# A change to a kernel

A Trainium2 kernel in Tile for eight cores. Each change is traced through the code before it is run; then its result is given, and at the end why.

## The inputs

From the reference program:

~~~python
kernel_name = 'mk_adj_preln_d1_adj_512_c73bf2'
_drawn_inputs = setup_float32
def setup_float32(seed: int = 0):
    np.random.seed(seed)
    _w = jnp.asarray
    def _rec_inputs():
        import jax
        import jax.numpy as jnp
        _gk = jax.random.key(0)
        x = -0.0002928 + 1 * jax.random.normal(jax.random.fold_in(_gk, 1), (16, 1024, 512), jnp.float32)
        _w = (1.0 + jnp.arange(1024, dtype=jnp.float32)) ** -0.5
        _w = _w / _w.mean()
        _pij = jnp.clip(0.0078125 * _w[:, None] * _w[None, :], 0.0, 1.0)
        _a = jax.random.uniform(jax.random.fold_in(_gk, 2), (1024, 1024)) < _pij
        _a = jnp.logical_or(_a, jnp.eye(1024, dtype=bool))
        _af = _a.astype(jnp.float32)
        adj = _af
        return x, adj
    x, adj = _rec_inputs()
    def _L0_gnn_setup():
        import jax, jax.numpy as jnp
        import numpy as np
        B, N, D = (4, 2048, 512)
        H, HD = (8, 64)
        key = jax.random.key(0)
        ks = jax.random.split(key, 6)
        x = jax.random.normal(ks[0], (B, N, D), dtype=jnp.float32)
        adj = (jax.random.uniform(ks[1], (N, N)) < 0.1).astype(jnp.float32)
        adj = jnp.maximum(adj, jnp.eye(N, dtype=jnp.float32))
        s = 0.02
        Wq = jax.random.normal(ks[2], (D, H * HD), dtype=jnp.float32) * s
        Wk = jax.random.normal(ks[3], (D, H * HD), dtype=jnp.float32) * s
        Wv = jax.random.normal(ks[4], (D, H * HD), dtype=jnp.float32) * s
        bq = jnp.zeros((H * HD,), dtype=jnp.float32)
        bk = jnp.zeros((H * HD,), dtype=jnp.float32)
        bv = jnp.zeros((H * HD,), dtype=jnp.float32)
        return {'x': x, 'adj': adj, 'Wq': Wq, 'bq': bq, 'Wk': Wk, 'bk': bk, 'Wv': Wv, 'bv': bv}
    _L0_gnn_all = _L0_gnn_setup()
    _L0_gnn_in = {k: v for k, v in _L0_gnn_all.items() if k in ('Wq', 'bq', 'Wk', 'bk', 'Wv', 'bv', )}
    del _L0_gnn_all
    return {
        "x": x,
        "adj": adj,
        "L0_gnn_Wq": _L0_gnn_in["Wq"],
        "L0_gnn_bq": _L0_gnn_in["bq"],
        "L0_gnn_Wk": _L0_gnn_in["Wk"],
        "L0_gnn_bk": _L0_gnn_in["bk"],
        "L0_gnn_Wv": _L0_gnn_in["Wv"],
        "L0_gnn_bv": _L0_gnn_in["bv"],
    }
def setup_float32(seed=0):
    import zlib
    import numpy as np
    out = dict(_drawn_inputs(seed))
    spreads = {'L0_gnn_bq': (0.0, 0.8), 'L0_gnn_bk': (0.0, 0.8), 'L0_gnn_bv': (0.0, 0.1)}
    factors = {'L0_gnn_Wq': 7.476, 'L0_gnn_Wk': 6.99}
    for name, (base, spread) in spreads.items():
        noise = np.random.default_rng([zlib.crc32(name.encode()), seed]).standard_normal(out[name].shape)
        drawn = base * np.exp(spread * noise) if base else spread * noise
        out[name] = jnp.asarray(drawn.astype(out[name].dtype))
    for name, factor in factors.items():
        out[name] = (out[name] * factor).astype(out[name].dtype)
    return out
def setup_inputs():
    return {k: jnp.asarray(v).astype(jnp.bfloat16) for k, v in setup_float32(0).items()}
~~~

## The kernel

This version passes the check below.

~~~python
import concourse.bass as bass
import concourse.tile as tile
from concourse import mybir
from concourse.masks import make_identity
from concourse.libnrt import PhysicalAddress, get_dma_mask_from_physical, logical_to_physical_core_id
ACT = mybir.ActivationFunctionType
ALU = mybir.AluOpType
BF = mybir.dt.bfloat16
F32 = mybir.dt.float32
ET = mybir.EngineType
def input_shard_spec():
    return {}
def kernel(tc, ins, outs):
    nc = tc.nc
    x, adj = ins["x"], ins["adj"]
    wq, wk, wv = ins["L0_gnn_Wq"], ins["L0_gnn_Wk"], ins["L0_gnn_Wv"]
    bq, bk, bv = ins["L0_gnn_bq"], ins["L0_gnn_bk"], ins["L0_gnn_bv"]
    out = outs[0]
    units = [(b, qh, hp) for b in range(2) for hp in range(4) for qh in range(2)]
    pieces = [
        (3, 0, range(0, 8), 0, 256),
        (7, 0, range(0, 8), 256, 256),
        (11, 1, range(0, 8), 0, 256),
        (12, 1, range(0, 4), 256, 128),
        (13, 1, range(4, 8), 256, 128),
        (14, 1, range(0, 4), 384, 128),
        (15, 1, range(4, 8), 384, 128),
    ]
    npieces = len(pieces)
    place, opens = {}, set()
    for u, (b, qh, hp) in enumerate(units):
        for c, (last, pb, ts, c0, cn) in enumerate(pieces):
            if pb == b and qh * 4 in ts and c0 <= hp * 128 < c0 + cn:
                if c not in [p[0] for p in place.values()]:
                    opens.add(u)
                r0 = qh * 4 - ts[0]
                place[u] = (c, slice(r0, r0 + 4), slice(hp * 128 - c0, hp * 128 - c0 + 128))
    with (
        tc.sbuf_pool(name="const", bufs=1) as cp,
        tc.sbuf_pool(name="work", bufs=1) as wp,
        tc.psum_pool(name="ps", bufs=1) as pp,
    ):
        lands = [
            nc.dram_tensor(f"land{c}", [8, 128, len(ts) * cn], BF, kind="Internal")[:]
            for c, (_, _, ts, _, cn) in enumerate(pieces)
        ]
        xs = cp.tile([128, 16, 512], BF, name="xs")
        wq_s = cp.tile([128, 4, 512], BF, name="wq_s")
        wk_s = cp.tile([128, 4, 512], BF, name="wk_s")
        wv_s = cp.tile([128, 4, 512], BF, name="wv_s")
        bqk = cp.tile([128, 2, 4], BF, name="bqk")
        bv_s = cp.tile([128, 512], BF, name="bv_s")
        ident = cp.tile([128, 128], BF, name="ident")
        neghalf = cp.tile([128, 4], F32, name="neghalf")
        bqk32 = cp.tile([128, 2, 4], F32, name="bqk32")
        hT = [cp.tile([128, 8, 4, 128], BF, name=f"hT{b}") for b in range(2)]
        hn1 = cp.tile([128, 8, 512], BF, name="hn1")
        QT = [cp.tile([128, 4, 1024], BF, name=f"QT{b}") for b in range(2)]
        KT = [cp.tile([128, 4, 1024], BF, name=f"KT{b}") for b in range(2)]
        V = [cp.tile([128, 8, 8, 65], BF, name=f"V{b}") for b in range(2)]
        maskT = cp.tile([128, 8, 1024], BF, name="maskT")
        rec_all = cp.tile([128, 16, 2, 4], F32, name="rec_all")
        mv = cp.tile([128, 16, 2], F32, name="mv")
        rstd = cp.tile([128, 16], F32, name="rstd")
        pid = nc.sync.partition_id()
        xv = x.rearrange("b (t p) d -> p (b t) d", p=128)[:, bass.ds(pid * 16, 16), :]
        wqv = wq.rearrange("(k p) n -> p k n", p=128)
        nc.scalar.dma_start(out=wq_s[:, 0:2, :], in_=wqv[:, 0:2, :])
        for t in range(4):
            nc.sync.dma_start(out=xs[:, t, :], in_=xv[:, t, :])
        nc.scalar.dma_start(out=wq_s[:, 2:4, :], in_=wqv[:, 2:4, :])
        nc.sync.dma_start(out=wk_s[:], in_=wk.rearrange("(k p) n -> p k n", p=128))
        nc.sync.dma_start(out=xs[:, 4:6, :], in_=xv[:, 4:6, :])
        nc.sync.dma_start(out=xs[:, 6:8, :], in_=xv[:, 6:8, :])
        nc.sync.dma_start(out=wv_s[:], in_=wv.rearrange("(k p) n -> p k n", p=128))
        nc.sync.dma_start_transpose(out=maskT[:, :, 0:512], in_=adj[0:512, :])
        nc.sync.dma_start_transpose(out=maskT[:, :, 512:1024], in_=adj[512:1024, :])
        for t in range(8, 16, 4):
            nc.sync.dma_start(out=xs[:, t : t + 4, :], in_=xv[:, t : t + 4, :])
        warm = cp.tile([128, 512], BF, name="warm")
        nc.vector.memset(warm[:], 0.0)
        with tc.manual_schedule(engines={ET.Pool}):
            make_identity(nc, ident[:])
            nc.gpsimd.memset(neghalf[:], -0.5)
            with nc.allow_non_contiguous_dma("bias"):
                nc.gpsimd.dma_start(out=bqk[:, 0, :], in_=bq.rearrange("(h p) -> p h", p=128))
                nc.gpsimd.dma_start(out=bqk[:, 1, :], in_=bk.rearrange("(h p) -> p h", p=128))
        def ln_stats(ts):
            sts = []
            for n, t in enumerate(ts):
                st = wp.tile([128, 6], F32, name="st", bufs=4)
                sts.append(st)
                nc.vector.bn_stats(out=st[:], in_=xs[:, t, :])
                if n:
                    nc.vector.bn_aggr(out=mv[:, t - 1, :], in_=sts[n - 1][:])
            nc.vector.bn_aggr(out=mv[:, ts[-1], :], in_=sts[-1][:])
        def ln_rstd(ts):
            r, n = rstd[:, ts[0] : ts[-1] + 1], len(ts)
            nc.gpsimd.tensor_scalar(
                out=r, in0=mv[:, ts[0] : ts[-1] + 1, 1], scalar1=1e-5, scalar2=1.0, op0=ALU.add, op1=ALU.mult
            )
            nc.gpsimd.tensor_tensor(out=r, in0=r, in1=neghalf[:, :n], op=ALU.pow)
        def psum(tag, shape, dt):
            return pp.tile(shape, dt, name="f_" + tag, tag=tag, bufs=3 if tag == "S" else 1)
        def ln_norm(t, hn):
            nc.vector.tensor_scalar(
                out=hn, in0=xs[:, t, :], scalar1=mv[:, t, 0:1], scalar2=rstd[:, t : t + 1],
                op0=ALU.subtract, op1=ALU.mult,
            )
        def ln_tile(tag, t, eng=1):
            hn = wp.tile([128, 512], BF, name="hn", bufs=4)
            ln_norm(t, hn[:])
            ln_turn(tag, t, hn, eng)
        def ln_turn(tag, t, hn, eng):
            ps = psum(tag, [128, 4, 128], BF)
            for d in range(4):
                nc.tensor.transpose(ps[:, d, :], hn[:, d * 128 : (d + 1) * 128], ident[:])
            relu(hT[0][:, t, :, :], ps[:], eng)
        def relu(dst, src, eng):
            if eng:
                nc.scalar.activation(dst, src, ACT.Relu)
            else:
                nc.vector.tensor_scalar(out=dst, in0=src, scalar1=0.0, scalar2=None, op0=ALU.max)
        def qk_tile(ps, which, t):
            w = wq_s if which == 0 else wk_s
            for d in range(4):
                nc.tensor.matmul(
                    ps[:, t * 128 : (t + 1) * 128], lhsT=w[:, d, 0:128], rhs=hT[0][:, t, d, :],
                    start=(t == 0 and d == 0), stop=(t == 3 and d == 3), skip_group_check=True,
                )
        def mask_ne(half, k0, n):
            m = maskT[:, k0 : k0 + n, half * 512 : (half + 1) * 512]
            nc.vector.tensor_scalar(out=m, in0=m, scalar1=0.0, scalar2=None, op0=ALU.not_equal)
        def bias_residual(t):
            nc.gpsimd.tensor_tensor(out=xs[:, t, :], in0=xs[:, t, :], in1=bv_s[:], op=ALU.add)
        def f_qk(tag, b, which, hp, half, eng=0):
            w = wq_s if which == 0 else wk_s
            ps = psum(tag, [128, 512], F32)
            for d in range(4):
                nc.tensor.matmul(
                    ps[:], lhsT=w[:, d, hp * 128 : (hp + 1) * 128], rhs=hT[b][:, 4 * half : 4 * half + 4, d, :],
                    start=(d == 0), stop=(d == 3),
                )
            qk_out(ps, b, which, hp, half, eng)
        def qk_out(ps, b, which, hp, half, eng):
            dsl = (QT[b] if which == 0 else KT[b])[:, hp, half * 512 : (half + 1) * 512]
            if eng:
                nc.scalar.activation(dsl, ps[:], ACT.Identity, bias=bqk32[:, which, hp : hp + 1])
            else:
                nc.vector.tensor_scalar(
                    out=dsl, in0=ps[:], scalar1=bqk32[:, which, hp : hp + 1], scalar2=None, op0=ALU.add
                )
        def f_v(tag, b, kt, eng=0):
            ps = psum(tag, [128, 512], F32)
            for d in range(4):
                nc.tensor.matmul(
                    ps[:], lhsT=hT[b][:, kt, d, :], rhs=wv_s[:, d, :], start=(d == 0), stop=(d == 3),
                )
            src = ps[:].rearrange("p (h d) -> p h d", h=8)
            if eng:
                nc.scalar.activation(V[b][:, kt, :, 0:64], src, ACT.Copy)
            else:
                nc.vector.tensor_copy(V[b][:, kt, :, 0:64], src)
        P, pvt = {}, {}
        def s_step(g):
            u, i = divmod(g, 4)
            b, qh, hp = units[u]
            Pt = wp.tile([128, 2, 2, 512], BF, name="P", bufs=11)
            P[(u, i)] = Pt
            for r in range(2):
                kt = 2 * i + r
                ps = psum("S", [128, 2, 512], F32)
                for j in range(2):
                    nc.tensor.matmul(
                        ps[:, j, :],
                        lhsT=KT[b][64 * j : 64 * j + 64, hp, kt * 128 : (kt + 1) * 128],
                        rhs=QT[b][64 * j : 64 * j + 64, hp, qh * 512 : (qh + 1) * 512],
                        start=True, stop=True,
                    )
                nc.scalar.activation(Pt[:, r, :, :], ps[:], ACT.Exp, scale=0.125)
        def mask_step(g, split=False):
            u, i = divmod(g, 4)
            b, qh, hp = units[u]
            Pt = P[(u, i)]
            for r0, n in ((0, 1), (1, 1)) if split else ((0, 2),):
                m = maskT[:, 2 * i + r0 : 2 * i + r0 + n, qh * 512 : (qh + 1) * 512]
                nc.vector.tensor_tensor(
                    out=Pt[:, r0 : r0 + n], in0=Pt[:, r0 : r0 + n],
                    in1=m.unsqueeze(2).broadcast_to([128, n, 2, 512]), op=ALU.mult,
                )
        def pv_mms(u, j, kts, tag):
            b, qh, hp = units[u]
            if 0 in kts:
                pvt[(u, j)] = psum(tag, [128, 4, 65], F32)
            pv = pvt[(u, j)]
            for kt in kts:
                Pt = P[(u, kt // 2)]
                for qt in range(4):
                    nc.tensor.matmul(
                        pv[:, qt, :], lhsT=Pt[:, kt % 2, j, qt * 128 : (qt + 1) * 128],
                        rhs=V[b][:, kt, 2 * hp + j, :],
                        start=(kt == 0 and qt == 0), stop=(kt == 7 and qt == 3), skip_group_check=True,
                    )
        tmps, stages = {}, {}
        def epilogue(u, j):
            b, qh, hp = units[u]
            pv = pvt[(u, j)]
            if j == 0:
                tmps[u] = wp.tile([128, 4, 128], BF, name="tmp", bufs=2)
            tmp = tmps[u]
            rec = rec_all[:, u, j, :]
            nc.vector.reciprocal(out=rec, in_=pv[:, :, 64])
            nc.vector.tensor_tensor(
                out=tmp[:, :, 64 * j : 64 * j + 64], in0=pv[:, :, 0:64],
                in1=rec.unsqueeze(2).broadcast_to([128, 4, 64]), op=ALU.mult,
            )
            if j == 1:
                t0 = qh * 4
                c, rows, cols = place[u]
                if u in opens:
                    _, _, ts, _, cn = pieces[c]
                    stages[c] = wp.tile([128, len(ts), cn], BF, name=f"stg{cn}", bufs=2)
                eng = nc.vector if u == 15 else nc.gpsimd
                eng.tensor_tensor(
                    out=stages[c][:, rows, cols], in0=tmp[:],
                    in1=xs[:, b * 8 + t0 : b * 8 + t0 + 4, hp * 128 : (hp + 1) * 128], op=ALU.add,
                )
                if u == pieces[c][0]:
                    send(c)
        outv = out.rearrange("(r b) (t p) d -> p r b t d", b=2, p=128)
        def engines8(ps, pd):
            mask = get_dma_mask_from_physical(ps, pd)
            picked = [e for e in range(16) if mask >> e & 1][-8:]
            return sum(1 << e for e in picked)
        def send(c):
            _, b, ts, c0, cn = pieces[c]
            n = len(ts)
            rows, cols = slice(ts[0], ts[-1] + 1), slice(c0, c0 + cn)
            for arm in tc.SwitchCoreId([ET.Pool, ET.SP]):
                rank = arm.logical % 8
                if rank == 0:
                    if c == 0:
                        cc.wait_entry_barrier(synchronizes=lands)
                    nc.sync.dma_start(out=outv[:, 0, b, rows, cols], in_=stages[c][:])
                    cc.wait_inc(cc.sems[c], 56, acquire=[lands[c]])
                    for r in range(1, 8):
                        nc.sync.dma_start(
                            out=outv[:, r, b, rows, cols], in_=lands[c][r].rearrange("p (t d) -> p t d", t=n)
                        )
                else:
                    dst = logical_to_physical_core_id(arm.logical - rank, arm.node_id_4, trn_type="TRN2")
                    pa = PhysicalAddress.from_phys(dst, node_id=arm.node_id_4)
                    cc.remote_dma(
                        lands[c][rank], stages[c][:].rearrange("p t d -> p (t d)"), remote_sem=cc.sems[c],
                        pid=pa.pnc, routing_id=pa.rid, dma_engine_mask=engines8(arm.pa.phys, dst),
                    )
        D = 6
        G = 64
        pre = {g: [] for g in range(G + D + 1)}
        post = {g: [] for g in range(G + D + 1)}
        def qk(b, which, hp, half, eng=None):
            return lambda tag: f_qk(tag, b, which, hp, half, eng=1 - which if eng is None else eng)
        def vv(b, kt, eng=0):
            return lambda tag: f_v(tag, b, kt, eng)
        pre[2], post[2] = [qk(0, 0, 0, 1, 1)], [vv(0, 4, 1)]
        pre[3], post[3] = [vv(0, 5, 1)], [vv(0, 6, 0)]
        pre[4] = [vv(0, 7, 1)]
        pre[5] = [qk(0, 1, 1, 0, 1)]
        pre[6] = [qk(0, 0, 1, 0, 1)]
        queue = [qk(0, 1, 1, 1), qk(0, 0, 1, 1)]
        for hp in (2, 3):
            queue += [qk(0, 1, hp, 0), qk(0, 0, hp, 0), qk(0, 1, hp, 1), qk(0, 0, hp, 1)]
        queue += [qk(1, 1, 0, 0), qk(1, 0, 0, 0), qk(1, 1, 0, 1)] + [vv(1, k) for k in range(4)]
        queue += [qk(1, 0, 0, 1)] + [vv(1, k) for k in range(4, 8)]
        queue += [qk(1, 1, 1, 0), qk(1, 0, 1, 0)]
        n1 = len(queue)
        for n, f in enumerate(queue):
            pre[7 + n * 32 // n1].append(f)
        queue = [qk(1, 1, 1, 1), qk(1, 0, 1, 1)]
        for hp in (2, 3):
            queue += [qk(1, 1, hp, 0), qk(1, 0, hp, 0), qk(1, 1, hp, 1), qk(1, 0, hp, 1)]
        for n, f in enumerate(queue):
            pre[40 + 2 * n].append(f)
        with tc.manual_schedule(engines={ET.PE, ET.Activation, ET.DVE, ET.Pool}):
            wps = psum("F", [128, 512], F32)
            for n in range(24):
                nc.tensor.matmul(wps[:], lhsT=warm[:, 0:128], rhs=warm[:], start=True, stop=True)
            ln_stats([0, 1])
            ln_stats([2, 3])
            ln_rstd([0, 1])
            nc.gpsimd.tensor_copy(bqk32[:], bqk[:])
            ln_rstd([2, 3])
            nc.gpsimd.dma_start(out=bv_s[:], in_=bv.rearrange("(o n) -> o n", o=1).broadcast_to([128, 512]))
            qps = psum("F", [128, 512], F32)
            kps = psum("PV", [128, 512], F32)
            for t in range(4):
                ln_tile("S", t, eng=int(t != 2))
                if t:
                    qk_tile(qps, 0, t - 1)
                    qk_tile(kps, 1, t - 1)
            qk_tile(qps, 0, 3)
            qk_tile(kps, 1, 3)
            ln_stats([4, 5])
            ln_rstd([4, 5])
            for b in range(2):
                nc.gpsimd.memset(V[b][:, :, :, 64:65], 1.0)
            qk_out(kps, 0, 1, 0, 0, 0)
            qk_out(qps, 0, 0, 0, 0, 1)
            cc = None
            for g in range(G + D):
                if g < G:
                    s_step(g)
                if g == 0:
                    f_v("F", 0, 0, 1)
                    hns = []
                    for t in range(4, 8):
                        hns.append(wp.tile([128, 512], BF, name="hn", bufs=4))
                    ln_norm(4, hns[0][:])
                    ln_norm(5, hns[1][:])
                    ln_stats([6, 7])
                    ln_rstd([6, 7])
                    f_v("PV", 0, 1, 0)
                if g == 1:
                    ln_turn("F", 4, hns[0], 0)
                    ln_turn("PV", 5, hns[1], 0)
                    ln_norm(6, hns[2][:])
                    ln_norm(7, hns[3][:])
                    f_v("F", 0, 2, 1)
                    f_v("PV", 0, 3, 1)
                    ln_turn("F", 6, hns[2], 0)
                    ln_turn("PV", 7, hns[3], 1)
                    f_qk("F", 0, 1, 0, 1, eng=0)
                    mask_ne(0, 0, 8)
                for n, f in enumerate(pre[g]):
                    f("F")
                if 1 <= g <= G:
                    mask_step(g - 1)
                if g >= D:
                    u, i = divmod(g - D, 4)
                    j, half = divmod(i, 2)
                    pv_mms(u, j, range(4 * half, 4 * half + 4), "PV")
                    if half == 1:
                        epilogue(u, j)
                for n, f in enumerate(post[g]):
                    f("PV" if g < D else "F")
                if g == 2:
                    for t in range(8):
                        bias_residual(t)
                if g == 4:
                    mask_ne(1, 0, 8)
                if g in (7, 9, 11, 13):
                    ln_stats([g + 1, g + 2])
                    ln_rstd([g + 1, g + 2])
                if g in (9, 11, 13, 15):
                    ln_norm(g - 1, hn1[:, g - 9, :])
                    ln_norm(g, hn1[:, g - 8, :])
                if g in (12, 16):
                    t0 = g - 12
                    h2 = hn1[:, t0 : t0 + 4, :].rearrange("p t d -> p (t d)")
                    nc.vector.tensor_scalar(out=h2, in0=h2, scalar1=0.0, scalar2=None, op0=ALU.max)
                    nc.sync.dma_start_transpose(
                        out=hT[1][:, t0 : t0 + 4, :, :].rearrange("p t d q -> p (t d) q"), in_=h2
                    )
                if 16 <= g < 24:
                    bias_residual(g - 8)
                if g == 17:
                    ctx = tc.collective(replica_groups=[list(range(8))], shared_outs=lands, sems=npieces)
                    cc = ctx.__enter__()
        ctx.__exit__(None, None, None)
~~~

## The check

Each version is built for the chip and then run in the instruction-level simulator with its race detector on. The run must end, and the outputs must be finite and agree with the reference within bounds. A version can fail by a data race, a semaphore race, a deadlock, NaN or inf, wrong values, a read of memory that it has not written, or a refusal by the build. The simulator fills memory that was never written with NaN and refuses most reads of bytes that still belong to an earlier tile. Tile gives a tile its slot at its first write; tiles of one tag take their slots in the order in which the code first writes them, while other ready work may be reordered; a deadlock over slots is found when the kernel is built.

## Change 1, to the kernel above

~~~diff
--- before.py
+++ after.py
@@ -16,15 +16,15 @@
     wq, wk, wv = ins["L0_gnn_Wq"], ins["L0_gnn_Wk"], ins["L0_gnn_Wv"]
     bq, bk, bv = ins["L0_gnn_bq"], ins["L0_gnn_bk"], ins["L0_gnn_bv"]
     out = outs[0]
-    units = [(b, qh, hp) for b in range(2) for hp in range(4) for qh in range(2)]
+    units = [(0, qh, hp) for hp in range(4) for qh in range(2)]
+    units += [(1, qh, 2 * hh + i) for hh in range(2) for qh in range(2) for i in range(2)]
     pieces = [
         (3, 0, range(0, 8), 0, 256),
         (7, 0, range(0, 8), 256, 256),
-        (11, 1, range(0, 8), 0, 256),
-        (12, 1, range(0, 4), 256, 128),
-        (13, 1, range(4, 8), 256, 128),
-        (14, 1, range(0, 4), 384, 128),
-        (15, 1, range(4, 8), 384, 128),
+        (9, 1, range(0, 4), 0, 256),
+        (11, 1, range(4, 8), 0, 256),
+        (13, 1, range(0, 4), 256, 256),
+        (15, 1, range(4, 8), 256, 256),
     ]
     npieces = len(pieces)
     place, opens = {}, set()
@@ -141,6 +141,8 @@
                     ps[:], lhsT=w[:, d, hp * 128 : (hp + 1) * 128], rhs=hT[b][:, 4 * half : 4 * half + 4, d, :],
                     start=(d == 0), stop=(d == 3),
                 )
+                if d == 1:
+                    yield
             qk_out(ps, b, which, hp, half, eng)
         def qk_out(ps, b, which, hp, half, eng):
             dsl = (QT[b] if which == 0 else KT[b])[:, hp, half * 512 : (half + 1) * 512]
@@ -156,6 +158,8 @@
                 nc.tensor.matmul(
                     ps[:], lhsT=hT[b][:, kt, d, :], rhs=wv_s[:, d, :], start=(d == 0), stop=(d == 3),
                 )
+                if d == 1:
+                    yield
             src = ps[:].rearrange("p (h d) -> p h d", h=8)
             if eng:
                 nc.scalar.activation(V[b][:, kt, :, 0:64], src, ACT.Copy)
@@ -165,7 +169,7 @@
         def s_step(g):
             u, i = divmod(g, 4)
             b, qh, hp = units[u]
-            Pt = wp.tile([128, 2, 2, 512], BF, name="P", bufs=11)
+            Pt = wp.tile([128, 2, 2, 512], BF, name="P", bufs=13)
             P[(u, i)] = Pt
             for r in range(2):
                 kt = 2 * i + r
@@ -219,7 +223,7 @@
                 c, rows, cols = place[u]
                 if u in opens:
                     _, _, ts, _, cn = pieces[c]
-                    stages[c] = wp.tile([128, len(ts), cn], BF, name=f"stg{cn}", bufs=2)
+                    stages[c] = wp.tile([128, len(ts), cn], BF, name=f"stg{len(ts)}", bufs=2)
                 eng = nc.vector if u == 15 else nc.gpsimd
                 eng.tensor_tensor(
                     out=stages[c][:, rows, cols], in0=tmp[:],
@@ -254,36 +258,75 @@
                         lands[c][rank], stages[c][:].rearrange("p t d -> p (t d)"), remote_sem=cc.sems[c],
                         pid=pa.pnc, routing_id=pa.rid, dma_engine_mask=engines8(arm.pa.phys, dst),
                     )
-        D = 6
         G = 64
-        pre = {g: [] for g in range(G + D + 1)}
-        post = {g: [] for g in range(G + D + 1)}
-        def qk(b, which, hp, half, eng=None):
-            return lambda tag: f_qk(tag, b, which, hp, half, eng=1 - which if eng is None else eng)
-        def vv(b, kt, eng=0):
-            return lambda tag: f_v(tag, b, kt, eng)
-        pre[2], post[2] = [qk(0, 0, 0, 1, 1)], [vv(0, 4, 1)]
-        pre[3], post[3] = [vv(0, 5, 1)], [vv(0, 6, 0)]
-        pre[4] = [vv(0, 7, 1)]
-        pre[5] = [qk(0, 1, 1, 0, 1)]
-        pre[6] = [qk(0, 0, 1, 0, 1)]
-        queue = [qk(0, 1, 1, 1), qk(0, 0, 1, 1)]
-        for hp in (2, 3):
-            queue += [qk(0, 1, hp, 0), qk(0, 0, hp, 0), qk(0, 1, hp, 1), qk(0, 0, hp, 1)]
-        queue += [qk(1, 1, 0, 0), qk(1, 0, 0, 0), qk(1, 1, 0, 1)] + [vv(1, k) for k in range(4)]
-        queue += [qk(1, 0, 0, 1)] + [vv(1, k) for k in range(4, 8)]
-        queue += [qk(1, 1, 1, 0), qk(1, 0, 1, 0)]
-        n1 = len(queue)
-        for n, f in enumerate(queue):
-            pre[7 + n * 32 // n1].append(f)
-        queue = [qk(1, 1, 1, 1), qk(1, 0, 1, 1)]
-        for hp in (2, 3):
-            queue += [qk(1, 1, hp, 0), qk(1, 0, hp, 0), qk(1, 1, hp, 1), qk(1, 0, hp, 1)]
-        for n, f in enumerate(queue):
-            pre[40 + 2 * n].append(f)
+        proj = []
+        for u, (b, qh, hp) in enumerate(units):
+            prev = units[:u]
+            if (b, qh, hp) != (0, 0, 0):
+                proj.append((4 * u - 1, f_qk, b, 0, hp, qh))
+            if not any(p[0] == b and p[2] == hp for p in prev):
+                if (b, hp) != (0, 0):
+                    proj.append((4 * u - 1, f_qk, b, 1, hp, 0))
+                    proj.append((4 * u + 1, f_qk, b, 1, hp, 1))
+        for b in range(2):
+            for kt in range(2 if b == 0 else 0, 8):
+                proj.append((32 * b + 7.5 + (0.7 if kt > 3 else 0), f_v, b, kt))
+        proj.sort(key=lambda p: p[0])
+        gate = {}
+        for n, p in enumerate(proj):
+            if p[1] is f_v:
+                for s0 in (0, 1):
+                    if s0 == 1 or p[3] < 4:
+                        gate[32 * p[2] + s0] = n
+        rate = 2.4
+        plan = {g: [] for g in range(G + 1)}
+        nf, npv, done = 0, 0, 0.0
+        for g in range(2, G):
+            budget = rate * (g - 1)
+            while done + 0.5 <= budget:
+                u, i = divmod(npv, 4)
+                ready = g >= 4 * u + (1 if i % 2 == 0 else 3) + 3 and (npv not in gate or nf >= 2 * gate[npv] + 2)
+                due_pv = npv + 9
+                due_f = proj[nf // 2][0] - 1 if nf < 2 * len(proj) else 1000
+                if ready and (due_pv <= due_f or nf >= 2 * len(proj)) or (ready and due_f > g + 12):
+                    plan[g].append(("pv", npv))
+                    npv += 1
+                elif nf < 2 * len(proj):
+                    plan[g].append(("f", nf))
+                    nf += 1
+                else:
+                    break
+                done += 1
+        late = list(range(npv, G))
+        nproj = [0]
+        active = [None]
+        def do_fill(n):
+            _, fn, *args = proj[n // 2]
+            if n % 2 == 0:
+                nproj[0] += 1
+                active[0] = fn("F", *args, int(nproj[0] % 3 == 0))
+                next(active[0])
+            else:
+                for _ in active[0]:
+                    pass
+        def do_pv(n):
+            u, i = divmod(n, 4)
+            j, half = divmod(i, 2)
+            pv_mms(u, j, range(4 * half, 4 * half + 4), "PV")
+            if half == 1:
+                epilogue(u, j)
+        def whole(gen):
+            for _ in gen:
+                pass
+        def bn(t):
+            st = wp.tile([128, 6], F32, name="st", bufs=4)
+            nc.vector.bn_stats(out=st[:], in_=xs[:, t, :])
+            return st
+        def aggr(t, st):
+            nc.vector.bn_aggr(out=mv[:, t, :], in_=st[:])
         with tc.manual_schedule(engines={ET.PE, ET.Activation, ET.DVE, ET.Pool}):
             wps = psum("F", [128, 512], F32)
-            for n in range(24):
+            for n in range(26):
                 nc.tensor.matmul(wps[:], lhsT=warm[:, 0:128], rhs=warm[:], start=True, stop=True)
             ln_stats([0, 1])
             ln_stats([2, 3])
@@ -291,58 +334,66 @@
             nc.gpsimd.tensor_copy(bqk32[:], bqk[:])
             ln_rstd([2, 3])
             nc.gpsimd.dma_start(out=bv_s[:], in_=bv.rearrange("(o n) -> o n", o=1).broadcast_to([128, 512]))
+            hns = [wp.tile([128, 512], BF, name="hn", bufs=8) for t in range(8)]
+            for t in range(4):
+                ln_norm(t, hns[t][:])
             qps = psum("F", [128, 512], F32)
             kps = psum("PV", [128, 512], F32)
             for t in range(4):
-                ln_tile("S", t, eng=int(t != 2))
+                ln_turn("S", t, hns[t], int(t < 2))
                 if t:
                     qk_tile(qps, 0, t - 1)
                     qk_tile(kps, 1, t - 1)
             qk_tile(qps, 0, 3)
             qk_tile(kps, 1, 3)
-            ln_stats([4, 5])
+            st4 = bn(4)
+            qk_out(kps, 0, 1, 0, 0, 0)
+            qk_out(qps, 0, 0, 0, 0, 1)
+            st5 = bn(5)
+            aggr(4, st4)
+            aggr(5, st5)
             ln_rstd([4, 5])
+            ln_stats([6, 7])
+            ln_rstd([6, 7])
             for b in range(2):
                 nc.gpsimd.memset(V[b][:, :, :, 64:65], 1.0)
-            qk_out(kps, 0, 1, 0, 0, 0)
-            qk_out(qps, 0, 0, 0, 0, 1)
+            s_step(0)
+            whole(f_v("F", 0, 0, 0))
+            s_step(1)
+            def turn2(tag, t):
+                ps = psum(tag, [128, 2, 4, 128], BF)
+                for r in range(2):
+                    ln_norm(t + r, hns[t + r][:])
+                    for d in range(4):
+                        nc.tensor.transpose(ps[:, r, d, :], hns[t + r][:, d * 128 : (d + 1) * 128], ident[:])
+                relu(hT[0][:, t : t + 2, :, :], ps[:], 0)
+            turn2("PV", 4)
+            turn2("F", 6)
+            whole(f_qk("PV", 0, 1, 0, 1, 0))
+            whole(f_v("F", 0, 1, 1))
+            mask_ne(0, 0, 8)
+            mask_step(0)
             cc = None
-            for g in range(G + D):
+            for g in range(2, G + 1):
                 if g < G:
                     s_step(g)
-                if g == 0:
-                    f_v("F", 0, 0, 1)
-                    hns = []
-                    for t in range(4, 8):
-                        hns.append(wp.tile([128, 512], BF, name="hn", bufs=4))
-                    ln_norm(4, hns[0][:])
-                    ln_norm(5, hns[1][:])
-                    ln_stats([6, 7])
-                    ln_rstd([6, 7])
-                    f_v("PV", 0, 1, 0)
-                if g == 1:
-                    ln_turn("F", 4, hns[0], 0)
-                    ln_turn("PV", 5, hns[1], 0)
-                    ln_norm(6, hns[2][:])
-                    ln_norm(7, hns[3][:])
-                    f_v("F", 0, 2, 1)
-                    f_v("PV", 0, 3, 1)
-                    ln_turn("F", 6, hns[2], 0)
-                    ln_turn("PV", 7, hns[3], 1)
-                    f_qk("F", 0, 1, 0, 1, eng=0)
-                    mask_ne(0, 0, 8)
-                for n, f in enumerate(pre[g]):
-                    f("F")
-                if 1 <= g <= G:
+                masked = False
+                for kind, n in plan[g]:
+                    if not masked and kind == "pv":
+                        mask_step(g - 1)
+                        masked = True
+                    if kind == "f":
+                        do_fill(n)
+                    else:
+                        do_pv(n)
+                    if not masked:
+                        mask_step(g - 1)
+                        masked = True
+                if not masked:
                     mask_step(g - 1)
-                if g >= D:
-                    u, i = divmod(g - D, 4)
-                    j, half = divmod(i, 2)
-                    pv_mms(u, j, range(4 * half, 4 * half + 4), "PV")
-                    if half == 1:
-                        epilogue(u, j)
-                for n, f in enumerate(post[g]):
-                    f("PV" if g < D else "F")
+                if g == G:
+                    for n in late:
+                        do_pv(n)
                 if g == 2:
                     for t in range(8):
                         bias_residual(t)
~~~

### Trace

1. The hunks in order.
 - `units`/`pieces`: batch 1 now runs hp pairs per qh; six pieces replace seven (semaphore count, `lands` shapes, `place`, `opens`).
 - `f_qk`, `f_v`: become generators that yield after d == 1; PSUM tag "F" or "PV".
 - `P`: bufs 11 to 13.
 - Stage tag: `stg{len(ts)}`.
 - `pre`/`post`/`D`: replaced by `proj`, `gate`, `plan`, `late`, `do_fill`, `do_pv`.
 - Warm-up: 26 matmuls.
 - Preamble: `hn` bufs 8, `ln_turn`, `bn`/`aggr`, `turn2` with a [128,2,4,128] PSUM tile.
 - Main loop: starts at g = 2 and follows `plan[g]`.

2. Pieces. Units 8..15 are (1,0,0), (1,0,1), (1,1,0), (1,1,1), (1,0,2), (1,0,3), (1,1,2), (1,1,3). Piece (9,1,range(0,4),0,256) covers units 8 and 9: r0 = 0, columns 0:128 and 128:256. Piece (11, ...) has `ts` 4..7, so r0 = 4 − 4 = 0, and covers units 10 and 11. Pieces 13 and 15 cover 12,13 and 14,15 in the same way, with column 256 − 256 = 0 first. Each stage byte is written before its `send`, and the opener is the first unit each time.

3. Stage slots. Tag `stg8` holds two tiles of 8·256·2 = 4096 B, and `stg4` holds four tiles of 2048 B over two slots. Piece 4 opens at unit 12, after pieces 2 and 3 were sent at units 9 and 11 in program order, so the slot's readers precede its next writer and Tile orders the reuse.

4. Space. Per partition the growth is P +8 KiB, hn +4 KiB, stages +2 KiB. The whole comes to roughly 193 KiB against the about 208 KiB the Trainium skill's SBUF page gives as usable. PSUM: S takes 3 × 4 KiB (6 banks), F and PV one bank each; `turn2` is 2·4·128·2 B = 2048 B, one bank. It fits.

5. Generators. Does an unfinished "F" tile meet another "F" tile? `do_fill(n)` begins at even n and drains at odd n, and `nf` rises in order, so one F group is open at a time; PV groups between the halves use tag "PV". The preamble calls go through `whole`. This closes.

6. Preamble. `s_step(0)` and `s_step(1)` read kt 0..3 of KT[0] hp 0 (written by `qk_out(kps, 0, 1, 0, 0, 0)`) and QT[0] hp 0 half 0. `s_step(2)` at g = 2 reads kt 4,5, written by `whole(f_qk("PV", 0, 1, 0, 1, 0))`. V tiles 0 and 1 are produced here. `turn2` calls `ln_norm` for 4..7 after `ln_rstd([6, 7])`. All producers precede their readers.

7. `proj`, built by hand. Unit 1 gives Q at key 3. Unit 2 (0,0,1) is the first with hp 1: Q at 7, K half 0 at 7, K half 1 at 4·2+1 = 9. V of batch 0: kt 2,3 at 7.5; kt 4..7 at 8.2. Unit 3 Q at 11; unit 4 Q 15, K 15, K 17. Sorted: 0 Q u1; 1 Q u2; 2 K u2 half 0; 3,4 V2,V3; 5..8 V4..V7; 9 K u2 half 1; 10 Q u3; 11, 12 and 13 unit 4. Thus project 9 is fill halves 18 and 19. The gates are gate[0] = 4 (needs nf ≥ 10) and gate[1] = 8 (needs nf ≥ 18).

8. `plan` by hand. In the trips below, `done` after trip g is the first count that fails `done + 0.5 <= 2.4*(g-1)`.
 - g = 2: budget 2.4, done 2: f0, f1.
 - g = 3: budget 4.8, done 5: f2..f4.
 - g = 4: 7.2, done 7: f5, f6.
 - g = 5: 9.6, done 10: f7..f9.
 - g = 6: 12.0, done 12. Is a PV chosen? npv = 0 is ready (nf = 10) with due_pv = 9, while due_f = 8.2 − 1 = 7.2; 9 <= 7.2 is false and 7.2 > 18 is false. So f10, f11.
 - g = 7: 14.4, done 14: f12, f13.
 - g = 8: 16.8, done 17: f14..f16.
 - g = 9: 19.2, done 19: f17, then due_f = 9 − 1 = 8, still below 9, so f18. At done 19 the test 19.5 <= 19.2 is false.
 - g = 10: 21.6, done 22: f19, then pv0 and pv1.

9. Does each projection precede its score step? Unit 1 Q completes in trip 2 (needed at s_step(4)); unit 2 Q completes in trip 3 and K half 0 in trip 4 (needed at s_step(8)). K half 1 of hp 1: f18 in trip 9 issues only d = 0 and 1; f19 in trip 10 issues d = 2 and 3 and then `qk_out`, the sole writer of KT[0][:, 1, 512:1024]. The loop body opens with `if g < G: s_step(g)` before walking `plan[g]`. s_step(10) is u = 2, i = 2, hence kt = 4 and 5, reading `KT[b][64 * j : 64 * j + 64, hp, kt * 128 : (kt + 1) * 128]`, i.e. KT[0][:, 1, 512:768]. That read stands before the write in program order.

10. Can anything rescue it? PE is under `manual_schedule`, so its instructions keep this order, and Tile derives dependencies from the order traced: the later `qk_out` becomes a write after that read and waits for it. KT[0] is a `const` tile with bufs 1; nothing else writes hp 1 half 1, neither the preamble (hp 0 only) nor f4/f5 (half 0). The bytes are unwritten at s_step(10), on every schedule.

11. P slots: s_step(13) reuses the slot of P(0,0), whose last reader is pv2. Trip 11 takes f20, f21; trip 12 takes pv2, pv3. So pv2 precedes s_step(13), and there is no slot cycle there.

12. Weighing. Layout, tags, PSUM and slots close. The certain fault is the one-trip-late K projection: the scores of unit 2 for keys 512..767 come from never-written KT bytes, which hold the simulator's NaN. The first thing met is the read of unwritten memory at s_step(10); NaN through the Exp would be its consequence. The forecast is a failure on a read of never-written memory.

Verdict before the run: it reads memory that it has not written, or goes out of bounds (chance of passing: 4 in 100).

### Result

The version read memory that it had not written, or went out of bounds.

~~~text
concourse.bass_interp.WorkerFailure: Worker process crashed during simulation: 1 (exit code 1), 2 (exit code 1), 3 (exit code 1), 4 (exit code 1), 5 (exit code 1), 6 (exit code 1), 7 (exit code 1), 8 (exit code 1)
Worker 1 raised RuntimeError: Attempt to read data for sbuf tensor KT0_117 (id: 20) accessed memory that's uninitialized
(The other workers' errors are in this exception's `raised`, and on stderr.)
~~~

## Trying a fix

Step 9 found it: KT0 in the message is KT[0], whose hp 1 half 1 is read by s_step(10) before f19. The budget alone ends each trip in `plan`; the repair must let due work overrun it, projections and PV alike.

~~~diff
--- before.py
+++ after.py
@@ -284,5 +284,9 @@
         for g in range(2, G):
             budget = rate * (g - 1)
-            while done + 0.5 <= budget:
+            while (
+                done + 0.5 <= budget
+                or npv + 10 <= g
+                or (nf < 2 * len(proj) and proj[nf // 2][0] <= g)
+            ):
                 u, i = divmod(npv, 4)
                 ready = g >= 4 * u + (1 if i % 2 == 0 else 3) + 3 and (npv not in gate or nf >= 2 * gate[npv] + 2)
~~~

Trip 9 now takes f19 too, and every later projection ends by the trip its key names. Forced V work around trip 41 could starve PV and its 13 P slots; `npv + 10 <= g` puts pv31 into trip 41, before s_step(43) reuses that slot. Counted by hand, 60 PV steps fit before the late ones, and no slot is reused early. Remaining risk: faults in the preamble or the sends that the first error hid. Chance of passing: 87 in 100.

The patched version passed the check.

The pass confirms that projections forced by their keys cure the fault. The projections stay in two halves among PV work; only the fixed pace yields in crowded trips. "The budget alone ends each trip" is too strong: the `else: break` also ends trips 61 and 63. A key that is not a whole number falls due one trip later than its whole part: the last three V projections with key 40.2 end in trip 41, and `gate` holds their reader until then. The `npv + 10 <= g` term was not tested alone, a higher `rate` is another place to mend, and the patched version was not run on a chip.

## Why change 1 failed

The message and the code give the rule: bytes must be written before they are read. Before the change, the table placed this projection by hand: `qk(0, 1, 1, 1)` headed the queue that starts at `pre[7]`, three trips before its reader. A chip would be harmed too, because the code computes those scores from whatever the SBUF bytes held and never recomputes them (not run).

The trace in hindsight. The forecast was right. Steps 8 and 9 decided it, and both hold: step 8 counts the items per trip, and step 9 sets the last half of the projection against the score step that opens the next trip. Recounted, the gates 4 and 8, the sorted list, the stage, PSUM and SBUF sums and the slot of P(0,0) agree with the code. The message fits step 10's claim that no other line writes hp 1, half 1. The first run stopped at that read, so it did not itself confirm what steps 2 and 3 closed about the stages; the patched version, which keeps those lines, passed with them.

To carry over. When a change replaces hand-placed producers by a paced plan, count the producers issued before each consumer step: a sort key or due time only ranks the work, and the half-finished last producer of a trip must be checked against the step that opens the next trip.
